# A change to a kernel

A Trainium2 kernel in raw Bass. Each change is traced through the code before it is run; then its result is given, and at the end why.

## The inputs

From the reference program:

~~~python
kernel_name = 'mk_cond_resid_d4_seqx_r8_055f47'
~~~

The reference program's inputs, by name, type and shape:

~~~text
x: float32 [8, 128, 512]
itok_B_2_6: int32 [8]
itok_B_1_7: int32 [8]
itok_B_0_23: int32 [8]
itok_Bx16_0_63: int32 [8, 16]
itok_B_207_1644: int32 [8]
L0_cond_W_gate: float32 [1376, 512]
L0_cond_W_up: float32 [1376, 512]
L0_cond_W_down: float32 [512, 1376]
L0_cond_A_gate: float32 [1, 16, 16, 512]
L0_cond_B_gate: float32 [1, 16, 1376, 16]
L0_cond_A_up: float32 [1, 16, 16, 512]
L0_cond_B_up: float32 [1, 16, 1376, 16]
L0_cond_A_down: float32 [1, 16, 16, 1376]
L0_cond_B_down: float32 [1, 16, 512, 16]
L1_cond_weight: float32 [512, 512]
L1_cond_bias: float32 [512]
L1_cond_lora_a_weights: float32 [8, 16, 512]
L1_cond_lora_b_weights: float32 [8, 512, 16]
L1_cond_scaling_factors: float32 [8]
L2_cond_W: float32 [512, 512]
L2_cond_b: float32 [512]
L2_cond_lora_As: float32 [32, 512, 16]
L2_cond_lora_Bs: float32 [32, 16, 512]
L3_cond_Wq: float32 [4096, 512]
L3_cond_Wk: float32 [1024, 512]
L3_cond_Wv: float32 [1024, 512]
L3_cond_Wo: float32 [512, 4096]
L3_cond_q_norm_w: float32 [128]
L3_cond_k_norm_w: float32 [128]
L3_cond_k_cache: float32 [64, 32, 8, 128]
L3_cond_v_cache: float32 [64, 32, 8, 128]
~~~

## The kernel

This version passes the check below. Parts that the changes do not touch are left out, as marked.

~~~python
from contextlib import ExitStack
import numpy as np
import concourse.bass as bass
from concourse import mybir
F32 = mybir.dt.float32
F32R = mybir.dt.float32r
I32 = mybir.dt.int32
ALU = mybir.AluOpType
ACT = mybir.ActivationFunctionType
AX = mybir.AxisListType
P = 128
B, S, H = 8, 128, 512
KT = H // P
R = 16
F = 1376
FT = -(-F // P)
FROWS = [min(P, F - P * j) for j in range(FT)]
FSUB = 16
FPART = F // FSUB
OSUB = 4
BLK = 4
NT = B * S
TB = BLK * S
D, HQ, HK = 128, 32, 8
REP = HQ // HK
PAGES, PSIZE, NPP = 64, 32, 16
L = NPP * PSIZE
LT = L // P
NK = L + S
JT = NK // P
G = 2
NPAIR = HK // G
HP = G * REP
NH = HP + G
SCALE0, SCALE2 = 0.5, 2.0
SCALE = 1.0 / float(np.sqrt(D))
THETA, EPS = 10000.0, 1e-6
NEG = -1e30
TWO_PI = 2.0 * np.pi
FIRST = 1
ROUND = 1.5 * 2.0 ** 23
class Count:
    def __init__(self, sem, base=0):
        self.sem, self.base, self.n = sem, base, 0
    def inc(self, ins):
        self.n += 1
        return ins.then_inc(self.sem, 1)
    def value(self, back=0):
        return self.base + (self.n - back)
def build_program(nc, a):
    x, out = a["x"], a["out"]
    x_scratch = nc.dram_tensor("x3_transposed", [B, P, 2 * KT * S], F32).ap()
    rope_scratch = nc.dram_tensor("rope_tables", [B, P, 4 * D], F32).ap()
    ctx = ExitStack()
    with ctx:
        def sem(name):
            return ctx.enter_context(nc.semaphore(name))
        def tensor(scope, name, shape, dt=F32):
            return scope.enter_context(nc.sbuf_tensor(name, shape, dt))
        bank = [ctx.enter_context(nc.psum_tensor(f"bank{i}", [P, 512], F32)) for i in range(2)]
        wide = [ctx.enter_context(nc.psum_tensor(f"wide{i}", [P, 1024], F32)) for i in range(2)]
        tail = [ctx.enter_context(nc.psum_tensor(f"tail{i}", [P, 512], F32)) for i in range(2)]
# ... lines 63 to 121 left out
        def flat(t, names):
            return t.rearrange(f"p {names} -> p ({names})")
# ... lines 124 to 127 left out
        NB = FSUB * B * R
# ... lines 129 to 132 left out
        NO = OSUB * B * R
# ... lines 134 to 165 left out
        NLOOP = (FT - 5) // 2
        class Uses:
            def __init__(self):
                self.n, self.loop = [0, 0, 0], [0, 0, 0]
            def value(self, i):
                return self.loop[i] + self.n[i]
            def take(self, i):
                self.n[i] += 1
                return self.value(i)
# ... lines 175 to 191 left out
        GATE_STEP, DOWN_STEP = (2, 2, 4), (1, 1, 2)
        def rows(j):
            return FROWS[j] if isinstance(j, int) else P
        def tile(t, j):
            return t[:, j] if isinstance(j, int) else t[:, bass.ds(j, 1)].rearrange("p o n -> p (o n)")
        def half(c):
            return slice(c * TB, (c + 1) * TB)
        def quarter(i):
            return wide[i // 2][:, (i % 2) * TB:(i % 2 + 1) * TB]
        def spread(wait, perm, n, sub, dst):
            return [(wait, [perm[0:n, c + i, :] for i in range(4)], P, n,
                     dst.rearrange("q (p j) -> q j p", j=sub)[:, c:c + 4, :]) for c in range(0, sub, 4)]
# ... lines 204 to 212 left out
        def copy_jobs(eng, copy, which, uses, jobs):
            for i, (_, pieces, n, cols, dst) in enumerate(jobs):
                v = uses.take(i % 2)
                if i % 2 == which:
                    eng.wait_ge(m_full[which], v)
                    src = bank[which][0:n, 0:len(pieces) * P].rearrange("p (t c) -> p t c", c=P)
                    copy(dst, src[:, :, 0:cols]).then_inc(m_free[which], 1)
        def w12_dst(w, t):
            return w[:, :, :, t * P:(t + 1) * P]
        def gate_tile(name, j):
            return a[name][j * P:j * P + rows(j), :] if isinstance(j, int) else a[name][bass.ds(j * P, P), :]
        def down_tile(j):
            w = a["L0_cond_W_down"]
            return (w[:, j * P:j * P + rows(j)] if isinstance(j, int) else w[:, bass.ds(j * P, P)]).rearrange("(t p) f -> p t f", p=P)
        def load_gate_up(eng, j, buf):
            n = rows(j)
            for w, name in enumerate(("L0_cond_W_gate", "L0_cond_W_up")):
                eng.dma_start(w_raw[0:n, buf, w, :], gate_tile(name, j)).then_inc(s_wr[buf], 16)
        def load_down(eng, j, buf):
            eng.dma_start(wd_raw[:, buf, :, 0:rows(j)], down_tile(j)).then_inc(s_wdr[buf], 16)
        with nc.Block() as block:
# ... lines 234 to 267 left out
                def gather(dst, index, src, done):
                    nc.gpsimd.indirect_dma_start(
                        dst, None, src, bass.IndirectOffsetOnAxis(ap=index, axis=0)).then_inc(done, 16)
# ... lines 271 to 297 left out
                def begin(i):
                    v = uses.value(i)
                    if not (isinstance(v, int) and v == 0):
                        pe.wait_ge(m_free[i], v)
                def fill(i, pieces, n, cols):
                    begin(i)
                    for c, piece in enumerate(pieces):
                        m = piece.shape[0]
                        last = nc.tensor.transpose(bank[i][0:n, c * P:c * P + cols], piece, ident[0:m, 0:m])
                    uses.take(i)
                    last.then_inc(m_full[i], 1)
                def jobs_of(jobs):
                    for i, (wait, pieces, n, cols, _) in enumerate(jobs):
                        pe.wait_ge(*wait)
                        fill(i % 2, pieces, n, cols)
                def lora_rows(aT, c, t, masked):
                    if masked:
                        pe.wait_ge(s_mask, masked)
                    for k in range(KT):
                        last = nc.tensor.matmul(tail[t][:, :], aT(k), xT[:, k, half(c)], start=(k == 0), stop=(k == KT - 1))
                    last.then_inc(s_tf, 1)
                def both_parts(out, w, rhs, start):
                    for w_part, r_part in ((0, 0), (0, 1), (1, 0)):
                        last = nc.tensor.matmul(out, w(w_part), rhs(r_part), start=(start and w_part + r_part == 0), stop=False)
                    return last
# ... lines 323 to 336 left out
                def gate_prepare(j, buf):
                    n = rows(j)
                    pe.wait_ge(s_wr[buf], (j - buf) * 16 + 32)
                    for w in range(2):
                        fill(w, [w_raw[0:n, buf, w, k * P:(k + 1) * P] for k in range(KT)], P, n)
# ... lines 342 to 357 left out
                def w12_jobs(i, w):
                    pe.wait_ge(s_w12[i], 16)
                    for t in range(KT):
                        fill(t % 2, [w12_raw[:, t, k * P:(k + 1) * P] for k in range(KT)], P, P)
                for c in range(2):
                    def down_prepare(j, buf):
                        n = rows(j)
                        pe.wait_ge(s_wdr[buf], (j - buf) * 8 + (c * (FT // 2 + 1 - buf) + 1) * 16)
                        fill(buf, [wd_raw[:, buf, t, 0:n] for t in range(KT)], n, P)
                    def down_use(j, buf):
                        n = rows(j)
                        first, end = (isinstance(j, int) and j == e for e in (0, FT - 1))
                        pe.wait_ge(m_free[buf], uses.value(buf))
                        pe.wait_ge(s_al, j + (c * FT + 1))
                        ins = nc.tensor.matmul(tail[c][:, :], ad_ring[0:n, buf, :], tile(act, j)[0:n, half(c)], start=first, stop=end)
                        if end:
                            ins.then_inc(s_tf, 1)
                        for h in range(KT):
                            last = both_parts(quarter(h), lambda i: wdT[0:n, buf, i, h * P:(h + 1) * P], lambda i: act_hl[0:n, buf, i, :], first)
                        last.then_inc(s_d, 1)
# ... lines 378 to 416 left out
            def _(act_e):
# ... lines 418 to 426 left out
                def high(i, dst, src):
                    act_e.wait_ge(m_full[i], uses.take(i))
                    uses.take(2)
                    ac.copy(dst, src).then_inc(s_hi, 1)
# ... lines 431 to 439 left out
                def gate_prepare(j, buf):
                    n = rows(j)
                    for w in range(2):
                        high(w, wT[:, buf, w, 0, :, 0:n], bank[w][:, :].rearrange("p (k c) -> p k c", k=KT)[:, :, 0:n])
                    if not isinstance(j, int) or j + 2 < FT:
                        load_gate_up(act_e, j + 2, buf)
                    for w, t in enumerate((bgT, buT)):
                        cols = t[:, j * P:j * P + n] if isinstance(j, int) else t[:, bass.ds(j * P, P)]
                        last = ac.copy(b_ring[:, buf, w, 0:n], cols)
                    last.then_inc(s_ring, 1)
                def gate_use(j, buf):
                    n = rows(j)
                    for c in range(2):
                        act_e.wait_ge(s_gu, j * 2 + (c + 1))
                        ac.activation(silu[0:n, c, :], wide[c][0:n, 0:TB], ACT.Silu).then_inc(s_si, 1)
                in_steps(act_e, uses, GATE_STEP, gate_prepare, gate_use, lambda: copy_jobs(act_e, ac.copy, 0, uses, late_jobs))
                act_e.dma_start(w12_raw, a["L1_cond_weight"].rearrange("(t p) h -> p t h", p=P)).then_inc(s_w12[0], 16)
                act_e.wait_ge(m_free[1], uses.value(1))
                act_e.wait_ge(s_act, 2 * FT)
                def w12_jobs(w):
                    for t in range(KT):
                        high(t % 2, w12_dst(w, t)[:, 0], bank[t % 2][:, :].rearrange("p (k c) -> p k c", k=KT))
                def updated(n, c):
                    for h in range(KT):
                        act_e.wait_ge(s_x1, 2 * KT * n + KT * c + h + 1)
                        ac.copy(xh[:, 0, h, half(c)], xT[:, h, half(c)]).then_inc(s_xh, 1)
                for c in range(2):
                    def down_prepare(j, buf):
                        n = rows(j)
                        if not isinstance(j, int) or j >= 2:
                            act_e.wait_ge(s_d, j + (c * FT - 1))
                        ac.copy(ad_ring[0:n, buf, :], tile(adT, j)[0:n, :])
                        ac.copy(act_hl[0:n, buf, 0, :], tile(act, j)[0:n, half(c)]).then_inc(s_ah, 1)
                        high(buf, wdT[0:n, buf, 0, :], bank[buf][0:n, :])
                        if not isinstance(j, int) or j + 2 < FT:
                            load_down(act_e, j + 2, buf)
                        elif c == 0:
                            load_down(act_e, buf, buf)
# ... lines 478 to 487 left out
                for i in range(B):
                    v = uses.take(i % 2)
                    if i % 2 == 0:
                        act_e.wait_ge(m_full[0], v)
                        ac.copy(x_acc[:, i, :], bank[0][:, :]).then_inc(m_free[0], 1)
            @block.vector
            def _(dve):
                step = Count(s_dve)
                uses = Uses()
                def then(ins):
                    step.inc(ins)
                    dve.wait_ge(s_dve, step.value())
                v = nc.vector
                dve.wait_ge(s_const, 9)
# ... lines 502 to 526 left out
                v.tensor_scalar(mask0[:, :], hot16[:, :], SCALE0, None, ALU.mult)
                v.tensor_scalar(mask2[:, :], hot16[:, :], SCALE2, None, ALU.mult).then_inc(s_rows, 1)
                for c in range(2):
                    for k in range(KT):
# ... lines 531 to 533 left out
                def order(i):
                    dve.wait_ge(s_bgu[i], 16 * B)
                    v.tensor_copy(bgu_perm[i][0:FPART].rearrange("p j (b r) -> p b j r", r=R),
                                  bgu_raw[i][0:FPART].rearrange("p b (j r) -> p b j r", r=R)).then_inc(s_perm, 1)
                masks = Count(s_tf)
                def mask_rows(dst, t, c, mask):
                    masks.n += 1
                    dve.wait_ge(s_tf, masks.value())
                    v.tensor_tensor(dst[:, half(c)].rearrange("p (b c) -> p b c", b=BLK), tail[t][:, :].rearrange("p (b c) -> p b c", b=BLK),
                                    mask[:, c * BLK:(c + 1) * BLK].rearrange("p (b o) -> p b o", o=1).to_broadcast([P, BLK, S]),
                                    ALU.mult).then_inc(s_mask, 1)
# ... lines 545 to 550 left out
                def low(i, dst, src, hi):
                    uses.take(i)
                    dve.wait_ge(s_hi, uses.take(2))
                    v.tensor_tensor(dst, src, hi, ALU.subtract).then_inc(m_free[i], 1)
                def gate_prepare(j, buf):
                    n = rows(j)
                    for w in range(2):
                        low(w, wT[:, buf, w, 1, :, 0:n], bank[w][:, :].rearrange("p (k c) -> p k c", k=KT)[:, :, 0:n], wT[:, buf, w, 0, :, 0:n])
                def gate_use(j, buf):
                    n = rows(j)
                    for c in range(2):
                        dve.wait_ge(s_si, j * 2 + (c + 1))
                        v.tensor_tensor(tile(act, j)[0:n, half(c)], silu[0:n, c, :], wide[c][0:n, TB:2 * TB], ALU.mult).then_inc(s_act, 1)
                in_steps(dve, uses, GATE_STEP, gate_prepare, gate_use, lambda: copy_jobs(dve, v.tensor_copy, 1, uses, late_jobs))
                dve.wait_ge(s_scale, 16)
                then(v.tensor_scalar(mask1[:, :], hot16[:, :], scale1[:, 0:1], None, ALU.mult))
                def w12_jobs(w):
                    for t in range(KT):
                        low(t % 2, w12_dst(w, t)[:, 1], bank[t % 2][:, :].rearrange("p (k c) -> p k c", k=KT), w12_dst(w, t)[:, 0])
                def update(n, c, bias):
                    dve.wait_ge(s_grp, 2 * KT * n + KT * c + KT)
                    for h in range(KT):
                        if bias is None:
                            ins = v.tensor_tensor(xT[:, h, half(c)], quarter(h), xT[:, h, half(c)], ALU.add)
                        else:
                            ins = v.scalar_tensor_tensor(xT[:, h, half(c)], quarter(h), bias[:, h:h + 1], xT[:, h, half(c)], ALU.add, ALU.add)
                        ins.then_inc(s_x1, 1)
                def low_x(n, c):
                    for h in range(KT):
                        dve.wait_ge(s_xh, 2 * KT * n + KT * c + h + 1)
                        v.tensor_tensor(xh[:, 1, h, half(c)], xT[:, h, half(c)], xh[:, 0, h, half(c)], ALU.subtract).then_inc(s_xl, 1)
                for c in range(2):
                    def down_prepare(j, buf):
                        n = rows(j)
                        dve.wait_ge(s_ah, j + (c * FT + 1))
                        v.tensor_tensor(act_hl[0:n, buf, 1, :], tile(act, j)[0:n, half(c)], act_hl[0:n, buf, 0, :], ALU.subtract).then_inc(s_al, 1)
                        low(buf, wdT[0:n, buf, 1, :], bank[buf][0:n, :], wdT[0:n, buf, 0, :])
                    in_steps(dve, uses, DOWN_STEP, down_prepare, lambda j, buf: None)
# ... lines 589 to 615 left out
def build_attention(nc, a, ctx, tensor, sem, bank, wide, tail, ident, lane_f, seqlens, row_kv, prime, x_acc, x_scratch, rope_scratch, out):
    QW = HP * D
# ... lines 618 to 628 left out
    qk = tensor(ctx, "qk", [P, NH, D])
    ra = tensor(ctx, "ra", [P, NH, D])
    rb = tensor(ctx, "rb", [P, REP + G, D])
    qT = tensor(ctx, "qT", [P, G, REP * S])
    kT = tensor(ctx, "kT", [P, G, NK])
    pr = tensor(ctx, "pr", [P, HP, NK])
# ... lines 635 to 645 left out
    bias = tensor(ctx, "bias", [P, NK])
    ss = tensor(ctx, "ss", [P, NH])
    var = tensor(ctx, "var", [P, NH])
    rs = tensor(ctx, "rs", [P, NH])
    nt = tensor(ctx, "nt", [P, NH])
    mx = tensor(ctx, "mx", [P, HP])
    nm = tensor(ctx, "nm", [P, HP])
    den = tensor(ctx, "den", [P, HP])
    rden = tensor(ctx, "rden", [P, HP])
    tick = tensor(ctx, "tick", [P, 3])
    s_in = sem("norm_weights_loaded")
    s_w = sem("pair_weights_loaded")
    s_xt = sem("xTb_loaded")
    s_k = sem("cached_keys_loaded")
    s_v = sem("cached_values_loaded")
    s_rowsnow = sem("rows_now_ready")
    s_rowskv = sem("pair_rows_ready")
    s_carry = sem("pool_waits_carried")
    s_keyno = sem("key_numbers_made")
    s_trig = sem("angles_ready")
    s_sincos = sem("sines_ready")
    s_step = sem("dve_step3")
    s_wo = sem("out_weights_loaded")
    s_whi = sem("weights_high_part_ready")
    s_vnew = sem("new_values_copied")
    s_vhi = sem("values_high_part_ready")
    s_vs = sem("values_split")
    s_phi = sem("probs_high_part_ready")
    s_ropemade = sem("rope_tables_made")
    s_ropest = sem("rope_tables_stored")
    s_sq = sem("squares_ready")
    s_rope = sem("rotated")
    s_sfull = sem("scores_full")
    s_sfree = sem("scores_masked")
    s_nm = sem("negative_max_ready")
    s_exp = sem("exp_done")
    s_rden = sem("denominator_ready")
    s_p = sem("probs_ready")
    s_pv = sem("values_summed")
    s_o = sem("values_copied")
# ... lines 686 to 691 left out
    c_free = [sem(f"chunk_free{i}") for i in range(2)]
    NWJ = HP + 2 * G
    WC = NWJ // 2
    WO = HP // 2
    FRONT, BACK = (4, 4), (1, 1)
    TURN = [FRONT[i] + BACK[i] for i in range(2)]
    PRE = [WC + WO + FRONT[i] for i in range(2)]
    PAIRC = [WC + WO + B * TURN[i] for i in range(2)]
    def weight_jobs():
        for t in range(HP):
            yield [w_raw[:, t, k * P:(k + 1) * P] for k in range(KT)], wqT[:, :, :, t * P:(t + 1) * P]
        for t in range(2 * G):
            yield [wkv_raw[:, t, k * P:(k + 1) * P] for k in range(KT)], wkvT[:, :, :, t * P:(t + 1) * P]
    def out_job(h):
        return [wo_raw[:, t, h * D:(h + 1) * D] for t in range(KT)], woT[:, h, :]
    k_rows = a["L3_cond_k_cache"].rearrange("a s (e g) d -> (a s e) (g d)", g=G)
    v_rows = a["L3_cond_v_cache"].rearrange("a s (e g) d -> (a s e) (g d)", g=G)
    def unit(pair, b):
        return pair * B + b
    def turns(eng, turn):
        turn(0, 0, [WC, WC], True, False, "out")
        with eng.Fori(0, NPAIR - 1) as pair:
            with eng.Fori(0, B - 2) as last:
                turn(pair, last + 1, [pair * PAIRC[i] + last * TURN[i] + PRE[i] for i in range(2)], True, True, None)
            turn(pair, B - 1, [pair * PAIRC[i] + ((B - 2) * TURN[i] + PRE[i]) for i in range(2)], True, True, "next")
            turn(pair + 1, 0, [pair * PAIRC[i] + ((B - 1) * TURN[i] + PRE[i] + WC) for i in range(2)], True, True, "out")
        pair = NPAIR - 1
        with eng.Fori(0, B - 1) as last:
            turn(pair, last + 1, [last * TURN[i] + (pair * PAIRC[i] + PRE[i]) for i in range(2)], True, True, None)
        turn(NPAIR, 0, [pair * PAIRC[i] + (B - 1) * TURN[i] + PRE[i] for i in range(2)], False, True, None)
    def chunks(extra, h):
        if extra == "next":
            return [(i, job) for i, job in enumerate(weight_jobs()) if i * HP // NWJ == h]
        return [(h, out_job(h))] if extra == "out" else []
    with nc.Block() as block:
        @block.sync
        def _(sp):
            sp.dma_start(normw[:, 0, :], a["L3_cond_q_norm_w"].rearrange("(o d) -> o d", o=1).to_broadcast([P, D])).then_inc(s_in, 16)
            sp.dma_start(normw[:, 1, :], a["L3_cond_k_norm_w"].rearrange("(o d) -> o d", o=1).to_broadcast([P, D])).then_inc(s_in, 16)
            sp.dma_start(freq[:, :], a["inv_freq"].rearrange("(o d) -> o d", o=1).to_broadcast([P, D // 2])).then_inc(s_in, 16)
            sp.wait_ge(s_ropemade, 1)
            sp.dma_start(rope_scratch.rearrange("b p n -> p b n"), rope_all.rearrange("p b i j d -> p b (i j d)")).then_inc(s_ropest, 16)
            sp.wait_ge(s_yadd, NPAIR * B + FIRST)
            sp.dma_start(out.rearrange("b p h -> p b h"), x_acc[:, :, :]).then_inc(s_out, 16)
            sp.wait_ge(s_out, 16)
        @block.gpsimd
        def _(pool):
# ... lines 739 to 747 left out
            NCARRY = 1 + 3 * B
            def carry(n):
                pool.wait_ge(s_carry, n + FIRST)
                nc.gpsimd.tensor_tensor(tick[:, 2:3], tick[:, 1:2], tick[:, 1:2], ALU.add).then_inc(s_carry, 1)
            def loads(pair, b, n):
                u = unit(pair, b)
# ... lines 754 to 760 left out
                nc.gpsimd.dma_start(xTb[:, :, :, :].rearrange("p i k c -> p (i k c)"),
                                    x_scratch[bass.ds(b, 1)].rearrange("o p n -> (o p) n")).then_inc(s_xt, 16)
                pool.wait_ge(s_ropest, 16)
                nc.gpsimd.dma_start(rope[:, :, :].rearrange("p i d -> p (i d)"),
                                    rope_scratch[bass.ds(b, 1)].rearrange("o p n -> (o p) n")).then_inc(s_xt, 16)
                for t in range(LT):
                    nc.gpsimd.indirect_dma_start(k_raw[:, t, :], None, k_rows,
# ... lines 768 to 771 left out
            def split_values(pair, b, n):
                u = unit(pair, b)
                pool.wait_ge(s_pv, u * G + FIRST)
                pool.wait_ge(s_vnew, u + 1)
                pool.wait_ge(s_v, u * (16 * LT) + 16 * LT)
                carry(n)
                nc.gpsimd.tensor_copy(vt[:, 0, :, :], v_raw[:, :, :]).then_inc(s_vhi, 1)
                pool.wait_ge(s_vhi, u + 1)
                nc.gpsimd.tensor_tensor(vt[:, 1, :, :], v_raw[:, :, :], vt[:, 0, :, :], ALU.subtract).then_inc(s_vs, 1)
            def load_projections(pair):
                nc.gpsimd.dma_start(w_raw[:, :, :], a["L3_cond_Wq"][bass.ds(pair * QW, QW)].rearrange("(t p) h -> p t h", p=P)).then_inc(s_w, 16)
                nc.gpsimd.dma_start(wkv_raw[:, 0:G, :], a["L3_cond_Wk"][bass.ds(pair * (G * D), G * D)].rearrange("(t p) h -> p t h", p=P)).then_inc(s_w, 16)
                nc.gpsimd.dma_start(wkv_raw[:, G:2 * G, :], a["L3_cond_Wv"][bass.ds(pair * (G * D), G * D)].rearrange("(t p) h -> p t h", p=P)).then_inc(s_w, 16)
            def load_output(pair, n):
                pool.wait_ge(s_whi, pair * NWJ + HP)
                carry(n)
                nc.gpsimd.dma_start(wo_raw, a["L3_cond_Wo"][:, bass.ds(pair * QW, QW)].rearrange("(t p) e -> p t e", p=P)).then_inc(s_wo, 16)
# ... lines 789 to 812 left out
        def _(pe):
            def turn(pair, b, before, front, back, extra):
                n, u = unit(pair, b), unit(pair, b - 1)
                full = [Count(c, before[i]) for i, c in enumerate(c_full)]
                def begin(i):
                    pe.wait_ge(c_free[i], full[i].value() + FIRST)
                def project(i, w):
                    begin(i)
                    for k in range(KT):
                        for x_part, w_part in ((0, 0), (0, 1), (1, 0)):
                            last = nc.tensor.matmul(bank[i][:, :], xTb[:, x_part, k, :], w[:, w_part, k, :],
                                                    start=(k == 0 and x_part + w_part == 0), stop=(k == KT - 1 and x_part == 1))
                    full[i].inc(last)
                def transposes(i, pieces):
                    begin(i)
                    for c, piece in enumerate(pieces):
                        last = nc.tensor.transpose(bank[i][:, c * P:(c + 1) * P], piece, ident[:, :])
                    full[i].inc(last)
                def probs_of(g, j):
                    return [pr[:, g * REP + i, j * P:(j + 1) * P] for i in range(REP)]
                def probs_wide(g, w):
                    pe.wait_ge(s_p, u * HP + (g + 1) * REP + FIRST)
                    pe.wait_ge(t_free[w], u * G + g + FIRST)
                    for c, piece in enumerate(probs_of(g, 2 * w) + probs_of(g, 2 * w + 1)):
                        last = nc.tensor.transpose(wide[w][:, c * P:(c + 1) * P], piece, ident[:, :])
                    last.then_inc(t_full[w], 1)
                def sums(g, j):
                    for v_part, p_part in ((0, 0), (0, 1), (1, 0)):
                        last = nc.tensor.matmul(tail[g][:, :], vt[:, v_part, j, g * D:(g + 1) * D], prT[:, p_part, j, :],
                                                start=(j == 0 and v_part + p_part == 0), stop=(j == JT - 1 and v_part == 1))
                    return last
                def values(g, w):
                    pe.wait_ge(t_free[w], u * G + g + 1 + FIRST)
                    for j in (2 * w, 2 * w + 1):
                        sums(g, j)
                def values_new(g, i):
                    begin(i)
                    sums(g, JT - 1).then_inc(s_pv, 1)
                def score(h):
                    if h < 2:
                        pe.wait_ge(t_free[h], n * G + FIRST)
                        pe.wait_ge(s_sfree, n * HP + FIRST)
                    else:
                        pe.wait_ge(s_sfree, n * HP + (h - 1) + FIRST)
                    g, i = h // REP, h % REP
                    q = qT[:, g, i * S:(i + 1) * S]
                    nc.tensor.matmul(wide[h % 2][:, 0:L], q, kT[:, g, 0:L], start=True, stop=True)
                    nc.tensor.matmul(wide[h % 2][:, L:NK], q, kT[:, g, L:NK], start=True, stop=True).then_inc(s_sfull, 1)
                if front:
                    begin(0)
                    begin(1)
                    pe.wait_ge(s_xt, n * 32 + 32)
                    project(0, wkvT)
                    project(1, wqT[:, :, :, 0:REP * D])
# ... lines 867 to 890 left out
                if front:
                    transposes(0, [k_raw[:, t, D:2 * D] for t in range(LT)])
                def output(h0, m):
                    for h in range(h0, h0 + m):
                        if h % REP == 0:
                            pe.wait_ge(s_o, u * G + h // REP + 1 + FIRST)
                        last = nc.tensor.matmul(tail[0][:, :], oT[:, h // REP, (h % REP) * S:(h % REP + 1) * S], woT[:, h, :],
                                                start=(h == 0), stop=(h == HP - 1))
                    return last
                if back:
                    output(0, REP)
                if front:
                    pe.wait_ge(s_rope, n * G + 1 + FIRST)
                    transposes(1, [ra[:, i, :] for i in range(REP)])
                    transposes(0, [ra[:, REP + i, :] for i in range(G)])
                if back:
                    output(REP, REP).then_inc(s_y, 1)
                if front:
                    begin(0)
                    begin(1)
                    pe.wait_ge(s_rope, n * G + 2 + FIRST)
                    transposes(1, [ra[:, REP + G + i, :] for i in range(REP)])
                    rotated = full[1].value()
                    for h in range(HP):
                        if h == REP:
                            pe.wait_ge(c_free[1], rotated + FIRST)
                        score(h)
                        for i, (pieces, _) in chunks(extra, h):
                            if i == 0:
                                pe.wait_ge(*((s_w, pair * 48 + 96) if extra == "next" else (s_wo, pair * 16 + 16)))
                            transposes(i % 2, pieces)
            full = [Count(c) for c in c_full]
            pe.wait_ge(s_w, 48)
            for i, (pieces, _) in enumerate(weight_jobs()):
                pe.wait_ge(c_free[i % 2], full[i % 2].value() + FIRST)
                for c, piece in enumerate(pieces):
                    last = nc.tensor.transpose(bank[i % 2][:, c * P:(c + 1) * P], piece, ident[:, :])
# ... lines 928 to 930 left out
        def _(act):
            ac = nc.scalar
            act.wait_ge(s_trig, 1)
            for i in range(2):
                last = ac.activation(trig_out[:, i, :, :], trig_in[:, i, :, :], ACT.Sin)
            last.then_inc(s_sincos, 1)
            def high_weights(count, i, dst):
                act.wait_ge(c_full[i % 2], count)
                ac.copy(dst[:, 0], bank[i % 2][:, :].rearrange("p (t c) -> p t c", t=KT)).then_inc(s_whi, 1)
            def turn(pair, b, before, front, back, extra):
                n, u = unit(pair, b), unit(pair, b - 1)
                full0 = Count(c_full[0], before[0])
                def arrive():
                    full0.n += 1
                    act.wait_ge(c_full[0], full0.value())
                def squares(h0, m):
                    for h in range(h0, h0 + m):
                        last = ac.activation(ra[:, h, :], qk[:, h, :], ACT.Square, accum_out=ss[:, h:h + 1])
                    last.then_inc(s_sq, 1)
                def high_probs(g, w):
                    act.wait_ge(t_full[w], u * G + g + 1)
                    ac.copy(prT[:, 0, 2 * w:2 * w + 2, :], wide[w][:, :].rearrange("p (j c) -> p j c", j=2)).then_inc(s_phi, 1)
                def copy_values(g):
                    act.wait_ge(s_pv, u * G + g + 1 + FIRST)
                    ac.copy(oT[:, g, :], tail[g][:, :]).then_inc(s_o, 1)
                def exponential(h):
                    act.wait_ge(s_nm, n * HP + h + 1)
                    ac.activation(pr[:, h, :], pr[:, h, :], ACT.Exp, bias=nm[:, h:h + 1], scale=SCALE,
                                  accum_out=den[:, h:h + 1]).then_inc(s_exp, 1)
                def normalise(h):
                    act.wait_ge(s_rden, n * HP + h + 1)
                    ac.activation(pr[:, h, :], pr[:, h, :], ACT.Copy, scale=rden[:, h:h + 1]).then_inc(s_p, 1)
                if front:
                    arrive()
                    act.wait_ge(s_vs, n + FIRST)
                    ac.copy(v_raw[:, LT, :], bank[0][:, G * D:2 * G * D]).then_inc(s_vnew, 1)
                    act.wait_ge(s_rope, n * G + FIRST)
                    ac.copy(qk[:, REP:REP + G, :], bank[0][:, 0:G * D].rearrange("p (h d) -> p h d", d=D)).then_inc(c_free[0], 1)
                if back:
                    high_probs(0, 0)
                    high_probs(0, 1)
                    act.wait_ge(c_full[1], before[1] + (2 if front else 1))
                    ac.copy(prT[:, 0, JT - 1, :], bank[1][:, :]).then_inc(s_phi, 1)
                if front:
                    act.wait_ge(c_free[0], full0.value() + FIRST)
                    act.wait_ge(c_free[1], before[1] + 1 + FIRST)
                    squares(0, REP + G)
                    arrive()
                    ac.copy(qk[:, REP + G:NH, :], bank[0][:, :].rearrange("p (h d) -> p h d", d=D)).then_inc(c_free[0], 1)
                    act.wait_ge(c_free[0], full0.value() + FIRST)
                    squares(REP + G, REP)
                if back:
                    high_probs(1, 0)
                    high_probs(1, 1)
                    arrive()
                    ac.copy(prT[:, 0, JT - 1, :], bank[0][:, :]).then_inc(s_phi, 1)
                    copy_values(0)
                    copy_values(1)
                if front:
                    arrive()
                    ac.copy(kT[:, 1, 0:L], bank[0][:, :]).then_inc(c_free[0], 1)
                    arrive()
                    ac.copy(kT[:, :, L:NK], bank[0][:, 0:G * S].rearrange("p (g c) -> p g c", g=G)).then_inc(c_free[0], 1)
                    for h in range(HP):
                        exponential(h)
                        for i, (_, dst) in chunks(extra, h):
                            if extra == "next":
                                high_weights(before[i % 2] + (TURN[i % 2] + i // 2 + 1), i, dst)
                            elif i % 2 == 0:
                                arrive()
                                ac.copy(dst, bank[0][:, :]).then_inc(c_free[0], 1)
                        if h >= 2:
                            normalise(h - 2)
                    normalise(HP - 2)
                    normalise(HP - 1)
            for i, (_, dst) in enumerate(weight_jobs()):
                high_weights(i // 2 + 1, i, dst)
            turns(act, turn)
        @block.vector
        def _(dve):
            v = nc.vector
            step = Count(s_step)
            def then(ins):
                step.inc(ins)
                dve.wait_ge(s_step, step.value())
            dve.wait_ge(s_in, 48)
            v.tensor_copy(seq_f[:, :], seqlens[:, :])
# ... lines 1018 to 1025 left out
            for i, quarter in ((0, 0.0), (1, 0.25)):
# ... lines 1027 to 1033 left out
                then(v.tensor_scalar(red, red, -3.1415925, None, ALU.max))
            v.tensor_scalar(turned[:, 0, 0:1], pos[:, 0:1], 0.0, None, ALU.mult).then_inc(s_trig, 1)
            dve.wait_ge(s_sincos, 1)
            half = D // 2
# ... lines 1038 to 1048 left out
            NSTEP = 19
            def low_weights(count, i, dst):
                dve.wait_ge(s_whi, count)
                v.tensor_tensor(dst[:, 1], bank[i % 2][:, :].rearrange("p (t c) -> p t c", t=KT), dst[:, 0],
                                ALU.subtract).then_inc(c_free[i % 2], 1)
            def turn(pair, b, before, front, back, extra):
                n, u = unit(pair, b), unit(pair, b - 1)
                full1 = Count(c_full[1], before[1])
                at = Count(s_step, n * NSTEP + first_steps)
                def then(ins):
                    at.inc(ins)
                    dve.wait_ge(s_step, at.value())
                def arrive():
                    full1.n += 1
                    dve.wait_ge(c_full[1], full1.value())
                def root():
                    dve.wait_ge(s_sq, n * 2 + 2)
                    x_, y_, t_ = var[:, :], rs[:, :], nt[:, :]
                    then(v.tensor_scalar(x_, ss[:, :], 1.0 / D, EPS, ALU.mult, ALU.add))
                    then(v.tensor_scalar(y_.bitcast(I32), x_.bitcast(I32), -0.5, float(0x5F3759DF), ALU.mult, ALU.add))
                    for _ in range(4):
                        then(v.tensor_tensor(t_, y_, y_, ALU.mult))
                        then(v.scalar_tensor_tensor(t_, t_, -0.5, x_, ALU.mult, ALU.mult))
                        then(v.scalar_tensor_tensor(y_, t_, 1.5, y_, ALU.add, ALU.mult))
                def rotate(h0, m0, kinds):
                    for k0, m, kind in kinds:
                        q, o, s = qk[:, k0:k0 + m, :], ra[:, k0:k0 + m, :], rb[:, k0 - h0:k0 - h0 + m, :]
                        cos_w, sin_w = (rope[:, 2 * kind + i:2 * kind + i + 1, :] for i in range(2))
                        v.tensor_tensor(o, q, cos_w.to_broadcast([P, m, D]), ALU.mult)
                        v.tensor_tensor(s[:, :, 0:half], q[:, :, half:D], sin_w[:, :, 0:half].to_broadcast([P, m, half]), ALU.mult)
                        last = v.tensor_tensor(s[:, :, half:D], q[:, :, 0:half], sin_w[:, :, half:D].to_broadcast([P, m, half]), ALU.mult)
                    then(last)
                    o, s = ra[:, h0:h0 + m0, :], rb[:, 0:m0, :]
                    then(v.tensor_tensor(o, o, s, ALU.add))
                    v.tensor_tensor(o, o, rs[:, h0:h0 + m0].rearrange("p (h o) -> p h o", o=1).to_broadcast([P, m0, D]), ALU.mult).then_inc(s_rope, 1)
                def low_probs(g, w):
                    dve.wait_ge(s_phi, u * 6 + 3 * g + w + 1)
                    v.tensor_tensor(prT[:, 1, 2 * w:2 * w + 2, :], wide[w][:, :].rearrange("p (j c) -> p j c", j=2),
                                    prT[:, 0, 2 * w:2 * w + 2, :], ALU.subtract).then_inc(t_free[w], 1)
                def low_new(g):
                    dve.wait_ge(s_phi, u * 6 + 3 * g + 3)
                    v.tensor_tensor(prT[:, 1, JT - 1, :], bank[1 - g][:, :], prT[:, 0, JT - 1, :], ALU.subtract).then_inc(c_free[1 - g], 1)
                def mask_max(h):
                    dve.wait_ge(s_sfull, n * HP + h + 1 + HP)
                    v.memset(tick[:, 0:1], 0.0)
                    v.tensor_tensor_reduce(pr[:, h, :], wide[h % 2][:, 0:NK], bias[:, :], 1.0, -3.0e38, ALU.add, ALU.max,
                                           mx[:, h:h + 1]).then_inc(s_sfree, 1)
                    dve.wait_ge(s_sfree, n * HP + h + 1 + FIRST)
                    v.tensor_scalar(nm[:, h:h + 1], mx[:, h:h + 1], -SCALE, None, ALU.mult).then_inc(s_nm, 1)
                def reciprocal(h):
                    dve.wait_ge(s_exp, n * HP + h + 1)
                    v.reciprocal(rden[:, h:h + 1], den[:, h:h + 1]).then_inc(s_rden, 1)
                if front:
                    then(v.tensor_scalar(bias[:, :], key_no[:, :], seq_f[:, bass.ds(b, 1)], NEG, ALU.is_ge, ALU.mult))
                    arrive()
                    v.tensor_copy(qk[:, 0:REP, :], bank[1][:, :].rearrange("p (h d) -> p h d", d=D)).then_inc(c_free[1], 1)
                if back:
                    low_probs(0, 0)
                    low_probs(0, 1)
                    full1.n += 1
                    low_new(0)
                if front:
                    root()
                if back:
                    low_probs(1, 0)
                    low_probs(1, 1)
                    low_new(1)
                if front:
                    dve.wait_ge(s_xt, n * 32 + 32)
                    rotate(0, REP + G, ((0, REP, 0), (REP, G, 1)))
                    arrive()
                    v.tensor_copy(kT[:, 0, 0:L], bank[1][:, :]).then_inc(c_free[1], 1)
                    rotate(REP + G, REP, ((REP + G, REP, 0),))
                if front:
                    for g in range(G):
                        arrive()
                        v.tensor_copy(qT[:, g, :], bank[1][:, :]).then_inc(c_free[1], 1)
                if back:
                    dve.wait_ge(s_y, u + 1)
                    now = x_acc[:, bass.ds(B - 1 if isinstance(b, int) and b == 0 else b - 1, 1), :]
                    v.tensor_tensor(now, tail[0][:, :].rearrange("p (o h) -> p o h", o=1), now, ALU.add).then_inc(s_yadd, 1)
                if extra == "next":
                    dve.wait_ge(s_v, (pair + 1) * (B * 16 * LT))
                    v.tensor_scalar(row_kv[:, :], row_kv[:, :], 1.0, None, ALU.add).then_inc(s_rowskv, 1)
                if front:
                    dve.wait_ge(s_p, n * HP + FIRST)
                    for h in range(HP):
                        mask_max(h)
                        for i, (_, dst) in chunks(extra, h):
                            if extra == "next":
                                low_weights(pair * NWJ + (NWJ + i + 1), i, dst)
                            elif i % 2 == 1:
                                arrive()
                                v.tensor_copy(dst, bank[1][:, :]).then_inc(c_free[1], 1)
                        if h >= 2:
                            reciprocal(h - 2)
# ... lines 1145 to 1150 left out
_NAMES = ["x", "itok_B_2_6", "itok_B_1_7", "itok_B_0_23", "itok_Bx16_0_63", "itok_B_207_1644",
# ... lines 1152 to 1156 left out
def kernel(**inputs):
    import concourse.bacc as bacc
    from concourse.bass_utils import run_bass_kernel_spmd
    nc = bacc.Bacc("TRN2", target_bir_lowering=False, num_devices=1)
    arrays = {n: np.ascontiguousarray(inputs[n]) for n in _NAMES}
    arrays["inv_freq"] = (np.float32(1.0) / np.power(np.float32(THETA), np.arange(0, D, 2, dtype=np.float32) / np.float32(D))).astype(np.float32)
    args = {n: nc.dram_tensor(n, v.shape, mybir.dt.from_np(v.dtype), kind="ExternalInput").ap() for n, v in arrays.items()}
    args["out"] = nc.dram_tensor("out", [B, S, H], F32, kind="ExternalOutput").ap()
    build_program(nc, args)
    r = run_bass_kernel_spmd(nc, [arrays], core_ids=[0])
    return r.results[0]["out"]
~~~

## The check

Each version is built for the chip and then run in the instruction-level simulator with its race detector on. The run must end, and the outputs must be finite and agree with the reference within bounds. A version can fail by a data race, a semaphore race, a deadlock, NaN or inf, wrong values, a read of memory that it has not written, or a refusal by the build. The simulator fills memory that was never written with NaN and refuses most reads of bytes that still belong to an earlier tile.

## Change 1, to the kernel above

~~~diff
--- before.py
+++ after.py
@@ -652,6 +652,7 @@
     nm = tensor(ctx, "nm", [P, HP])
     den = tensor(ctx, "den", [P, HP])
     rden = tensor(ctx, "rden", [P, HP])
+    q_scale = tensor(ctx, "q_scale", [P, 2, NH])
     tick = tensor(ctx, "tick", [P, 3])
     s_in = sem("norm_weights_loaded")
     s_w = sem("pair_weights_loaded")
@@ -673,7 +674,9 @@
     s_phi = sem("probs_high_part_ready")
     s_ropemade = sem("rope_tables_made")
     s_ropest = sem("rope_tables_stored")
-    s_sq = sem("squares_ready")
+    s_kc = sem("new_keys_copied")
+    s_q0 = sem("first_queries_copied")
+    s_q1 = sem("second_queries_copied")
     s_rope = sem("rotated")
     s_sfull = sem("scores_full")
     s_sfree = sem("scores_masked")
@@ -719,6 +722,9 @@
         with eng.Fori(0, B - 1) as last:
             turn(pair, last + 1, [last * TURN[i] + (pair * PAIRC[i] + PRE[i]) for i in range(2)], True, True, None)
         turn(NPAIR, 0, [pair * PAIRC[i] + (B - 1) * TURN[i] + PRE[i] for i in range(2)], False, True, None)
+    def head(h):
+        i = h if h < REP else h + G
+        return slice(i, i + 1)
     def chunks(extra, h):
         if extra == "next":
             return [(i, job) for i, job in enumerate(weight_jobs()) if i * HP // NWJ == h]
@@ -943,10 +949,11 @@
                 def arrive():
                     full0.n += 1
                     act.wait_ge(c_full[0], full0.value())
-                def squares(h0, m):
-                    for h in range(h0, h0 + m):
-                        last = ac.activation(ra[:, h, :], qk[:, h, :], ACT.Square, accum_out=ss[:, h:h + 1])
-                    last.then_inc(s_sq, 1)
+                def squares(i, h0, m):
+                    for h in range(m):
+                        head = bank[i][:, h * D:(h + 1) * D]
+                        last = ac.activation(head, head, ACT.Square, accum_out=ss[:, h0 + h:h0 + h + 1])
+                    last.then_inc(c_free[i], 1)
                 def high_probs(g, w):
                     act.wait_ge(t_full[w], u * G + g + 1)
                     ac.copy(prT[:, 0, 2 * w:2 * w + 2, :], wide[w][:, :].rearrange("p (j c) -> p j c", j=2)).then_inc(s_phi, 1)
@@ -955,7 +962,7 @@
                     ac.copy(oT[:, g, :], tail[g][:, :]).then_inc(s_o, 1)
                 def exponential(h):
                     act.wait_ge(s_nm, n * HP + h + 1)
-                    ac.activation(pr[:, h, :], pr[:, h, :], ACT.Exp, bias=nm[:, h:h + 1], scale=SCALE,
+                    ac.activation(pr[:, h, :], pr[:, h, :], ACT.Exp, bias=nm[:, h:h + 1], scale=q_scale[:, 0, head(h)],
                                   accum_out=den[:, h:h + 1]).then_inc(s_exp, 1)
                 def normalise(h):
                     act.wait_ge(s_rden, n * HP + h + 1)
@@ -965,20 +972,21 @@
                     act.wait_ge(s_vs, n + FIRST)
                     ac.copy(v_raw[:, LT, :], bank[0][:, G * D:2 * G * D]).then_inc(s_vnew, 1)
                     act.wait_ge(s_rope, n * G + FIRST)
-                    ac.copy(qk[:, REP:REP + G, :], bank[0][:, 0:G * D].rearrange("p (h d) -> p h d", d=D)).then_inc(c_free[0], 1)
+                    ac.copy(qk[:, REP:REP + G, :], bank[0][:, 0:G * D].rearrange("p (h d) -> p h d", d=D)).then_inc(s_kc, 1)
+                    act.wait_ge(s_kc, n + 1)
+                    squares(0, REP, G)
+                    act.wait_ge(s_q0, n + 1)
+                    squares(1, 0, REP)
                 if back:
                     high_probs(0, 0)
                     high_probs(0, 1)
                     act.wait_ge(c_full[1], before[1] + (2 if front else 1))
                     ac.copy(prT[:, 0, JT - 1, :], bank[1][:, :]).then_inc(s_phi, 1)
                 if front:
-                    act.wait_ge(c_free[0], full0.value() + FIRST)
-                    act.wait_ge(c_free[1], before[1] + 1 + FIRST)
-                    squares(0, REP + G)
                     arrive()
-                    ac.copy(qk[:, REP + G:NH, :], bank[0][:, :].rearrange("p (h d) -> p h d", d=D)).then_inc(c_free[0], 1)
-                    act.wait_ge(c_free[0], full0.value() + FIRST)
-                    squares(REP + G, REP)
+                    ac.copy(qk[:, REP + G:NH, :], bank[0][:, :].rearrange("p (h d) -> p h d", d=D)).then_inc(s_q1, 1)
+                    act.wait_ge(s_q1, n + 1)
+                    squares(0, REP + G, REP)
                 if back:
                     high_probs(1, 0)
                     high_probs(1, 1)
@@ -992,13 +1000,13 @@
                     arrive()
                     ac.copy(kT[:, :, L:NK], bank[0][:, 0:G * S].rearrange("p (g c) -> p g c", g=G)).then_inc(c_free[0], 1)
                     for h in range(HP):
-                        exponential(h)
                         for i, (_, dst) in chunks(extra, h):
                             if extra == "next":
                                 high_weights(before[i % 2] + (TURN[i % 2] + i // 2 + 1), i, dst)
                             elif i % 2 == 0:
                                 arrive()
                                 ac.copy(dst, bank[0][:, :]).then_inc(c_free[0], 1)
+                        exponential(h)
                         if h >= 2:
                             normalise(h - 2)
                     normalise(HP - 2)
@@ -1062,7 +1070,7 @@
                     full1.n += 1
                     dve.wait_ge(c_full[1], full1.value())
                 def root():
-                    dve.wait_ge(s_sq, n * 2 + 2)
+                    dve.wait_ge(c_free[0], before[0] + 2 + FIRST)
                     x_, y_, t_ = var[:, :], rs[:, :], nt[:, :]
                     then(v.tensor_scalar(x_, ss[:, :], 1.0 / D, EPS, ALU.mult, ALU.add))
                     then(v.tensor_scalar(y_.bitcast(I32), x_.bitcast(I32), -0.5, float(0x5F3759DF), ALU.mult, ALU.add))
@@ -1070,6 +1078,8 @@
                         then(v.tensor_tensor(t_, y_, y_, ALU.mult))
                         then(v.scalar_tensor_tensor(t_, t_, -0.5, x_, ALU.mult, ALU.mult))
                         then(v.scalar_tensor_tensor(y_, t_, 1.5, y_, ALU.add, ALU.mult))
+                    v.tensor_scalar(q_scale[:, 0, :], y_, SCALE, None, ALU.mult)
+                    then(v.tensor_scalar(q_scale[:, 1, :], y_, -SCALE, None, ALU.mult))
                 def rotate(h0, m0, kinds):
                     for k0, m, kind in kinds:
                         q, o, s = qk[:, k0:k0 + m, :], ra[:, k0:k0 + m, :], rb[:, k0 - h0:k0 - h0 + m, :]
@@ -1078,9 +1088,7 @@
                         v.tensor_tensor(s[:, :, 0:half], q[:, :, half:D], sin_w[:, :, 0:half].to_broadcast([P, m, half]), ALU.mult)
                         last = v.tensor_tensor(s[:, :, half:D], q[:, :, 0:half], sin_w[:, :, half:D].to_broadcast([P, m, half]), ALU.mult)
                     then(last)
-                    o, s = ra[:, h0:h0 + m0, :], rb[:, 0:m0, :]
-                    then(v.tensor_tensor(o, o, s, ALU.add))
-                    v.tensor_tensor(o, o, rs[:, h0:h0 + m0].rearrange("p (h o) -> p h o", o=1).to_broadcast([P, m0, D]), ALU.mult).then_inc(s_rope, 1)
+                    return v.tensor_tensor(ra[:, h0:h0 + m0, :], ra[:, h0:h0 + m0, :], rb[:, 0:m0, :], ALU.add)
                 def low_probs(g, w):
                     dve.wait_ge(s_phi, u * 6 + 3 * g + w + 1)
                     v.tensor_tensor(prT[:, 1, 2 * w:2 * w + 2, :], wide[w][:, :].rearrange("p (j c) -> p j c", j=2),
@@ -1094,31 +1102,35 @@
                     v.tensor_tensor_reduce(pr[:, h, :], wide[h % 2][:, 0:NK], bias[:, :], 1.0, -3.0e38, ALU.add, ALU.max,
                                            mx[:, h:h + 1]).then_inc(s_sfree, 1)
                     dve.wait_ge(s_sfree, n * HP + h + 1 + FIRST)
-                    v.tensor_scalar(nm[:, h:h + 1], mx[:, h:h + 1], -SCALE, None, ALU.mult).then_inc(s_nm, 1)
+                    v.tensor_scalar(nm[:, h:h + 1], mx[:, h:h + 1], q_scale[:, 1, head(h)], None, ALU.mult).then_inc(s_nm, 1)
                 def reciprocal(h):
                     dve.wait_ge(s_exp, n * HP + h + 1)
                     v.reciprocal(rden[:, h:h + 1], den[:, h:h + 1]).then_inc(s_rden, 1)
                 if front:
                     then(v.tensor_scalar(bias[:, :], key_no[:, :], seq_f[:, bass.ds(b, 1)], NEG, ALU.is_ge, ALU.mult))
                     arrive()
-                    v.tensor_copy(qk[:, 0:REP, :], bank[1][:, :].rearrange("p (h d) -> p h d", d=D)).then_inc(c_free[1], 1)
+                    v.tensor_copy(qk[:, 0:REP, :], bank[1][:, :].rearrange("p (h d) -> p h d", d=D)).then_inc(s_q0, 1)
                 if back:
                     low_probs(0, 0)
                     low_probs(0, 1)
                     full1.n += 1
                     low_new(0)
                 if front:
-                    root()
+                    dve.wait_ge(s_xt, n * 32 + 32)
+                    dve.wait_ge(s_kc, n + 1)
+                    dve.wait_ge(s_q0, n + 1)
+                    then(rotate(0, REP + G, ((0, REP, 0), (REP, G, 1))))
                 if back:
                     low_probs(1, 0)
                     low_probs(1, 1)
                     low_new(1)
                 if front:
-                    dve.wait_ge(s_xt, n * 32 + 32)
-                    rotate(0, REP + G, ((0, REP, 0), (REP, G, 1)))
+                    root()
+                    keys = ra[:, REP:REP + G, :]
+                    v.tensor_tensor(keys, keys, rs[:, REP:REP + G].rearrange("p (h o) -> p h o", o=1).to_broadcast([P, G, D]), ALU.mult).then_inc(s_rope, 1)
                     arrive()
                     v.tensor_copy(kT[:, 0, 0:L], bank[1][:, :]).then_inc(c_free[1], 1)
-                    rotate(REP + G, REP, ((REP + G, REP, 0),))
+                    rotate(REP + G, REP, ((REP + G, REP, 0),)).then_inc(s_rope, 1)
                 if front:
                     for g in range(G):
                         arrive()
~~~

### Trace

1. Hunks in order.
- Allocation: `q_scale` [P,2,NH], 80 bytes per partition.
- Semaphores: `s_sq` goes; `s_kc`, `s_q0`, `s_q1` come.
- `head(h)`: a one-column slice index.
- ACT `squares(i, h0, m)`: squares in place in `bank[i]`, sums into `ss`, increments `c_free[i]`.
- ACT `exponential`: `scale` becomes a [P,1] operand.
- ACT front: key copy increments `s_kc`, then squares on banks 0 and 1; the second query copy increments `s_q1`, then squares on bank 0.
- ACT head loop: chunk copies move before `exponential(h)`.
- DVE `root`: waits on `c_free[0]`, writes `q_scale`.
- DVE `rotate`: returns the add, without the `rs` multiply.
- DVE `mask_max`: pointer scalar for `nm`.
- DVE front: query copy increments `s_q0`; first rotate moves before group 1's low parts, `root` after them; only keys are multiplied by `rs`.

2. Step count, since `NSTEP = 19` is unchanged. Before: bias 1, root 2 + 4·3 = 14, two rotates of 2 each, so 19. After: bias 1, first rotate `then(last)` plus the outer `then` = 2, root 14 + 1 = 15, second rotate 1. Total 19. For n = 0, 1 and the last front unit the bases agree. The back-only turn has no `then`.

3. Counts of `c_free`. Bank 0 in a front turn formerly took: key copy, second query copy, two kT copies = 4, plus `low_new(1)` = 1. Now `squares(0, REP, G)` and `squares(0, REP+G, REP)` replace the first two. Bank 1 loses the DVE query copy's increment and gains `squares(1, 0, REP)`. `FRONT, BACK = (4, 4), (1, 1)` still holds.

4. Bank accesses. Can ACT overwrite bank 0 while it is being copied? `act.wait_ge(s_kc, n + 1)` follows the copy with its increment; `s_kc` rises once per front turn and is unprimed, so n = 0 waits for 1. The squares touch columns 0:G*D only; the value copy read G*D:2*G*D. For bank 1, DVE waited for `c_full[1]`, copied and incremented `s_q0`; ACT waits for `n + 1`, which orders it behind PE's write and DVE's read. The second queries use `s_q1` likewise. PE refills only through `begin(i)`, after the last square's increment. ScalarE executes in FIFO order, and the waited-on final increment stands behind the earlier squares. The Trainium skill's PSUM page allows ScalarE to read PSUM and write 4-byte dtypes there, so fp32 in place is legal; the next project starts with `start=True`.

5. Index check on `ss`. Bank 0 keys go to columns 4,5; bank 1 queries to 0..3; second queries to 6..9. All ten columns are written. `head(h)` gives h for 0..3 and h + 2 for 4..7, so h = 4 maps to 6 and h = 7 to 9: the same layout. The local `head` in `squares` shadows only inside that function; `exponential` sees the outer one.

6. `root` waits `before[0] + 2 + FIRST`. Is that the second squares? In a front turn the first free is value +1 and the second +2 above the primed base. By then all three square groups have run on ACT, so `ss` is whole. Could another increment meet it? With `back`, DVE's own `low_new(1)` is the third; its bank fill passed `begin(0)`, which needed the second free. Without `back`, the third is an ACT copy of a fill that also passed `begin(0)`. Later increments may come before the wait is read, but the frees are chained, so the threshold is always crossed by the second squares. That closes the semaphore question on the printed lines.

7. The same chaining for mixed increments of `c_free[1]`: ACT's squares, then PE's `begin(1)`, PE's transposes, ACT's `s_phi`, DVE's `low_new(0)`. They cannot swap.

8. First rotate, now earlier. It reads `qk[0:6]`: waits on `s_q0` and `s_kc` at n + 1 cover both writers, and `s_xt` covers `rope`. It writes `ra`: could PE still be reading the previous turn's `ra`? DVE took both `qT` arrivals on bank 1, the last being PE's transposes of `ra[:, REP + G + i, :]`, issued after the other `ra` transposes; MATMULs complete in order according to the Trainium skill's TensorE page. ACT no longer writes `ra`. The outer `then` completes the add before the key multiply. `rb` is rewritten by the second rotate after that wait, and next turn's first write follows `then(bias)`.

9. Second rotate reads `qk[6:10]`; the root wait stands behind `s_q1`, hence behind the copy. It increments `s_rope` on the add, and the key multiply increments it once: two per turn, G = 2. The next turn's ACT overwrites `qk[REP:REP+G]` after `s_rope` at `n * G + FIRST`, meaning both rotates are done.

10. `q_scale` lifetimes. Row 0 has no `then` of its own; row 1, behind it on the FIFO VectorE, is waited on. `y_` is read after the last Newton `then`. ACT reads row 0 after `s_nm`, raised by a later DVE instruction that reads row 1. Next turn's overwrite: DVE's printed `reciprocal(h)` waits on `s_exp` per head; the final two calls fall in lines left out, but next turn's back work waits on `s_phi`, from prob transposes behind PE's `s_p` wait, hence behind every exponential. Unit 0 has no predecessor.

11. Does the moved chunk block form a cycle? In "next", jobs per h are 0,1 / 2 / 3,4 / 5 / 6,7 / 8 / 9,10 / 11. At h = 0 PE scores, transposes jobs 0 and 1; ACT copies high parts; DVE, after `mask_max(0)`, subtracts; then ACT runs exp(0). Middle, h = 4: ACT needs PE's jobs 6,7; PE's score(4) needs masks through 2, already done, and the banks' earlier jobs 4 and 5, freed at h = 2 and 3. DVE's `reciprocal(2)` needs exp(2), finished two trips before. At h = 7, job 11 needs job 9 freed at h = 6, and score(7) needs mask 5. "out" alternates engines: even on ACT, odd on DVE, without crossing. PE already stopped at h = 0 for `s_wo` or `s_w`, whose pool loads are partly left out; printed `load_output` waits on `s_whi` and `carry`, not on an exponential. Weight destinations are written only after PE's chunk transposes, behind this turn's projections and outputs.

12. Could bank 1's later release stall group 0? `squares(1)` sits behind `s_vs` at `n + FIRST`. `split_values` for unit u needs `s_pv` at `u * G + FIRST`, `s_vnew` and `s_v`, all from earlier turns. DVE's query copy precedes its back work. No cycle appears.

13. Arithmetic. Score rows are tokens on partitions, as is `rs`, so a row factor commutes with the matmul. `(raw + bias) * rs * SCALE` keeps the maximum, as the factor is positive; a masked -1e30 stays hugely negative, so exp is 0. Keys keep their multiply. Only rounding changes. ScalarE takes per-partition scale and bias together, by the Trainium skill's ScalarE page, and the VectorE scalar is an ordinary fp32 [P,1] operand.

14. Weighing: no fault was found. The riskiest new access is the in-place square of bank 1 after DVE's copy, closed by `act.wait_ge(s_q0, n + 1)`; next is the shared `c_free[0]` wait, closed by `begin(0)`. Some risk stays in unseen pool lines. The forecast is a pass.

Verdict before the run: it passes the check (chance of passing: 84 in 100).

### Result

The version passed the check.

## Why change 1 passed

A near version failed with a data race:

~~~text
RaceCondition: Single-core race (core 0)
READ(qk) without proper synchronization with prior op WRITE(qk) which is DVE instruction #254, but this READ is only synchronized with DVE instructions through #253.
Prior Instruction I-5400 : DVE TensorCopy wait:S[chunk_full1]>=7 out=[dt.float32@qk_set:[[1280, 128], [1, 512]]] in=[dt.float32@bank1_set:[[512, 128], [1, 512]]]  update:S[first_queries_copied]++1
Current Instruction I-5403 : DVE TensorTensor wait:S[new_keys_copied]>=1 out=[dt.float32@ra_set:[[1280, 128], [1, 512]]] in=[dt.float32@qk_set:[[1280, 128], [1, 512]], dt.float32@rope_set:[[512, 128], [0, 4], [1, 128]]] op=AluOpType.mult 
~~~

From that version to this one:

~~~diff
--- before.py
+++ after.py
@@ -1119,4 +1119,5 @@
                     dve.wait_ge(s_xt, n * 32 + 32)
                     dve.wait_ge(s_kc, n + 1)
+                    dve.wait_ge(s_q0, n + 1)
                     then(rotate(0, REP + G, ((0, REP, 0), (REP, G, 1))))
                 if back:
~~~

The change moves the first `rotate` ahead of `root()`, so it now reads `qk[:, 0:REP, :]` soon after DVE's own `v.tensor_copy(qk[:, 0:REP, :], ...)`. That write and that read are on one engine. The Trainium skill's VectorE page states that the DRAIN does not make a same-engine read-after-write safe, so a semaphore wait must stand between them. `dve.wait_ge(s_q0, n + 1)` is that wait, since the copy increments `s_q0`.

The near version lacks only this line. Its message names the DVE TensorCopy into `qk` that updates `first_queries_copied`, and a DVE TensorTensor `mult` that reads `qk` and whose printed wait is for `new_keys_copied`. `s_kc` rises from ACT's key copy and says nothing of DVE's copy.

The wait `chunk_full1>=7` is `WC` = 6 plus one arrival, so the pair belongs to the first turn, where `back` is False. In turns with `back`, DVE first waits on `s_phi`, which ACT raises after its own wait on `s_q0`; those turns are likely ordered without the line (not run).

Before the change, `root()` waited for `s_sq`, which ACT raised after waiting on `c_free[1]`, then the copy's increment. That protected the first rotate's read, which then came after `root()`.

On a chip. No chip run of this version is shown, and a pass in the simulator leaves that open.

The trace in hindsight. The forecast was right. Step 8 decided it: it pairs `s_q0` and `s_kc` with the two writers of `qk[0:6]`, which is the ordering the near version lost. Recounted: 19 steps per turn on `s_step`, four frees per bank in a front turn and one more with `back`, and the job grouping of step 11 all agree with the code. Step 14 ranked ACT's in-place square of bank 1 as riskiest; the near run shows that the same `s_q0` also guards DVE's own read. The doubt about left-out pool lines in steps 11 and 14 is settled for the simulator only.

To carry over. When a change moves a VectorE read closer to a VectorE write of the same tile, check that a wait that covers the write, such as one on the increment of the writer or of a later VectorE instruction, or an explicit drain, stands between them, above all in the first trip, where other work that ordered them is skipped.
